# A change to a kernel

A Trainium2 kernel in raw Bass. Each change is traced through the code before it is run; then its result is given, and at the end why.

## The inputs

From the reference program:

~~~python
kernel_name = 'mk_gnn_resnorm_d4_gnn_r8_8fa63c'
~~~

The reference program's inputs, by name, type and shape:

~~~text
x: float32 [6250, 128]
src: int32 [106250]
dst: int32 [106250]
edge_attr_128: float32 [106250, 128]
edge_attr_16: float32 [106250, 16]
edge_attr_64: float32 [106250, 64]
L0_gnn_eps: float32 [4]
L0_gnn_W1: float32 [4, 128, 128]
L0_gnn_b1: float32 [4, 128]
L0_gnn_bn1_g: float32 [4, 128]
L0_gnn_bn1_b: float32 [4, 128]
L0_gnn_W2: float32 [4, 128, 128]
L0_gnn_b2: float32 [4, 128]
L0_gnn_bn2_g: float32 [4, 128]
L0_gnn_bn2_b: float32 [4, 128]
L0_gnn_obn_g: float32 [4, 128]
L0_gnn_obn_b: float32 [4, 128]
L0_gnn_ln_g: float32 [128]
L0_gnn_ln_b: float32 [128]
L0_gnn_fp_W1: float32 [128, 256]
L0_gnn_fp_b1: float32 [256]
L0_gnn_fp_ln1_g: float32 [256]
L0_gnn_fp_ln1_b: float32 [256]
L0_gnn_fp_W2: float32 [256, 128]
L0_gnn_fp_b2: float32 [128]
L0_gnn_fp_ln2_g: float32 [128]
L0_gnn_fp_ln2_b: float32 [128]
L1_gnn_W_S_w: float32 [128, 128]
L1_gnn_W_S_b: float32 [128]
L1_gnn_W_T_w: float32 [128, 128]
L1_gnn_W_T_b: float32 [128]
L1_gnn_T_w: float32 [128, 64]
L1_gnn_T_b: float32 [128]
L2_gnn_We: float32 [16, 128]
L2_gnn_be: float32 [128]
L2_gnn_W1: float32 [4, 128, 128]
L2_gnn_b1: float32 [4, 128]
L2_gnn_W2: float32 [4, 128, 128]
L2_gnn_b2: float32 [4, 128]
L2_gnn_gamma: float32 [4, 128]
L2_gnn_beta: float32 [4, 128]
L3_gnn_WQ: float32 [128, 128]
L3_gnn_WK: float32 [128, 128]
L3_gnn_WV: float32 [128, 128]
L3_gnn_WE: float32 [128, 128]
L3_gnn_bn_gamma: float32 [128]
L3_gnn_bn_beta: float32 [128]
~~~

## The kernel

This version passes the check below. Parts that the changes do not touch are left out, as marked.

~~~python
from contextlib import ExitStack
import numpy as np
import concourse.bass as bass
from concourse import mybir
F32, I32, U8, U16 = mybir.dt.float32, mybir.dt.int32, mybir.dt.uint8, mybir.dt.uint16
BF16 = mybir.dt.bfloat16
ALU, ACT = mybir.AluOpType, mybir.ActivationFunctionType
PE_E, DVE_E, SP_E = mybir.EngineType.PE, mybir.EngineType.DVE, mybir.EngineType.SP
ds = bass.ds
N, E, D = 6250, 106250, 128
P = 128
LAYERS = 4
# ... lines 13 to 20 left out
RING = 4
# ... lines 22 to 24 left out
NT = 125
NTILES = N // NT
BKT = NTILES + 1
NODES_PAD = BKT * P
UNIT = 4
GSLOTS = P * UNIT
GROUPS = ((E + (UNIT - 1) * NTILES * NTILES) // UNIT + NTILES * (P - 1)) // P + 1
# ... lines 32 to 34 left out
GROUPS = TRIPS * Q
# ... lines 36 to 39 left out
HB = 8
PIECES = 8
PGROUPS = GROUPS // PIECES
# ... lines 43 to 50 stand in the diff
SWEEPS = NBLK // SLOTS_PS
AX = A64 + 2
REC = 328
AT_EH, AT_EA, AT_A64, AT_META = 0, D, 2 * D, 2 * D + AX
MSG_W = UNIT * D
XT, HT, AC, NA, RE = range(5)
SUMS_W = D + HEADS
def weight_columns():
    at, where = 0, {}
    for name, width in (("w1", LAYERS * D), ("w2", LAYERS * D), ("v1", LAYERS * D), ("v2", LAYERS * D),
                        ("f1", 2 * D), ("f2", 2 * D), ("ws", D), ("wt", D), ("we", D), ("kv", 2 * D), ("q", D)):
# ... lines 62 to 72 left out
def feature_columns():
    names = [f"{n}{l}" for n in ("b1", "bn1_g", "bn1_b", "b2", "bn2_g", "bn2_b", "obn_g", "obn_b", "v_b1")
             for l in range(LAYERS)] + ["s_b", "bn_g", "bn_b"]
# ... lines 76 to 79 left out
def network(do):
    do("setup")
    do("buckets")
    do("scatter")
    do("metadata")
    for l in range(LAYERS):
        act = ACT.Identity if l == LAYERS - 1 else ACT.Relu
        do("edges", "sum", l)
# ... lines 88 to 94 stand in the diff
    do("to_t", XT, 2 * D, 0, AC)
    do("to_t", XT, 2 * D, D, RE)
    do("linear_nat", [(AC, "f2", 0), (RE, "f2", D)], D, "f_b2", NA, None)
# ... lines 98 to 114 stand in the diff
    do("linear_nat", [(XT, "kv", 0)], 2 * D, None, AC, "kv")
# ... lines 116 to 122 stand in the diff
    if count > 1:
        with eng.Fori(1, count) as i:
            body(i, False)
def laps(eng, count, body):
    body(0, True, False)
    with eng.Fori(1, count - 1) as i:
        body(i, False, False)
    body(count - 1, False, True)
class Chain:
    def __init__(self, eng, sem):
        self.eng, self.sem, self.n, self.base, self.k = eng, sem, 0, None, 0
    def mark(self, ins):
        ins.then_inc(self.sem, 1)
        if self.base is None:
# ... lines 137 to 139 left out
    def wait(self):
        self.eng.wait_ge(self.sem, self.n if self.base is None else self.base + self.k)
# ... lines 142 to 145 left out
        self.base, self.k = self.n + i * per, 0
    def leave(self, trips, per):
        assert self.k == per, (self.k, per)
        self.n, self.base = self.n + trips * per, None
def program(nc, A):
    ctx = ExitStack()
    with ctx:
        def sb(name, shape, dt=F32):
            return ctx.enter_context(nc.sbuf_tensor(name, shape, dt))
        def sem(name):
            return ctx.enter_context(nc.semaphore(name))
# ... lines 157 to 160 left out
        node_row = {w: nc.dram_tensor(f"node_row_{w}", [UNITS], I32) for w in "ds"}
# ... lines 162 to 170 left out
        big = sb("big", [P, 5 * NODES_PAD])
# ... lines 172 to 175 left out
        node = {w: sb(f"node_{w}", [P, GROUPS * UNIT], U8) for w in "ds"}
        unit_at = {w: sb(f"unit_at_{w}", [P, GROUPS], I32) for w in "ds"}
# ... lines 178 to 196 left out
        ps = ctx.enter_context(nc.psum_tensor("ps", [P, 8, 512], F32))
        def T(b, n=N, rows_=P):
            return big[0:rows_, b * NODES_PAD:b * NODES_PAD + n]
# ... lines 200 to 210 left out
        def part_of_big(shape, start=None):
            if start is not None:
                at[0] = start
            n = int(np.prod(shape[1:]))
            v = big[0:shape[0], at[0]:at[0] + n]
            at[0] += n
            assert at[0] <= 5 * NODES_PAD
            if len(shape) == 5:
                v = v.rearrange("p (a b c d) -> p a b c d", a=shape[1], b=shape[2], c=shape[3])
            elif len(shape) == 4:
                v = v.rearrange("p (a b c) -> p a b c", a=shape[1], b=shape[2])
            elif len(shape) == 3:
                v = v.rearrange("p (a b) -> p a b", a=shape[1])
            return v
        meta_e = part_of_big([P, COLS, 3], HT * NODES_PAD).bitcast(I32)
        tiles_of_e = part_of_big([P, 2, COLS])
        tile_f = {w: tiles_of_e[:, k, :] for k, w in enumerate("ds")}
# ... lines 228 to 236 left out
        before = part_of_big([P, P])
        ones = part_of_big([P, P])
        tab = part_of_big([BKT, 2, 2 * BKT])
# ... lines 240 to 280 left out
        meta_in = part_of_big([P, GROUPS, UNIT, 4], HT * NODES_PAD).bitcast(I32)
        pair = part_of_big([P, GROUPS, 2], AC * NODES_PAD).bitcast(I32)
        group_at = part_of_big([P, GROUPS]).bitcast(I32)
        pair_to = part_of_big([P, GROUPS]).bitcast(I32)
        pair_blank = row_b[:, 0:2, :].rearrange("p a b -> p (a b)")[:, 0:GROUPS * 8].bitcast(I32)\
            .rearrange("p (g w) -> p g w", w=2)
        att_re = part_of_big([P, Q // 2, UNIT * REC], RE * NODES_PAD)
        att_gath = gath[:, :, :].rearrange("p r f -> p (r f)")[:, 0:(Q // 2 - 1) * UNIT * REC]\
            .rearrange("p (r w) -> p r w", w=UNIT * REC)
        assert UNIT * REC <= R_AT["v_b2"]
        def att_slot(q):
            if q < Q // 2:
# ... lines 293 to 302 stand in the diff
        node_f = weights[:, 0:GROUPS * UNIT]
        oht_r = weights[:, GROUPS * UNIT:GROUPS * UNIT + 2 * GSLOTS].rearrange("p (r k e) -> p r k e", r=2, k=PER)
        assert GROUPS * UNIT + 2 * GSLOTS <= W_AT["ws"]
        vs_r = gath[:, :, :].rearrange("p r f -> p (r f)")[:, 0:RING * PER * SUMS_W]\
            .rearrange("p (r k f) -> p r k f", r=RING, k=PER)
        assert RING * PER * SUMS_W <= 6 * MSG_W
        sums_at = big[0:NT, HT * NODES_PAD:HT * NODES_PAD + NTILES * SUMS_W].rearrange("p (t f) -> p t f", f=SUMS_W)
        hots = onehot[:, :, 0:UNIT * NT].rearrange("p r (k e) -> p r k e", e=NT)
# ... lines 311 to 328 left out
        pair_in, words_made = sem("pair_in"), sem("words_made")
        stored, gathered, ea_in = (sems(k, Q) for k in ("stored", "gathered", "ea_in"))
# ... lines 331 to 337 stand in the diff
        attn_ready, score_ready, exp_done = sem("attn_ready"), sem("score_ready"), sem("exp_done")
        q_hot, q_rows = sem("q_hot"), sem("q_rows")
# ... lines 340 to 344 left out
        added = sem("added")
        ln_fifth = sem("ln_fifth")
        mm_full, mm_free = sem("mm_full"), sem("mm_free")
        act_blk = sem("act_blk")
        var_ready, std_ready = sem("var_ready"), sem("std_ready")
        stat_ready = sem("stat_ready")
        ln_part = sem("ln_part")
# ... lines 352 to 361 stand in the diff
            def do(kind, *args):
                names = [kind, (kind, args[0])] if kind == "edges" else [kind]
                if kind in ("linear", "to_nat", "to_t", "linear_nat", "norm_linear", "norm_out", "conv", "attend") \
                        or (kind == "layer_norm" and args[5] is not None):
                    names.append("blocks")
                if kind == "layer_norm" and args[2] is not None:
                    names.append("scaled")
                if kind in ("norm_linear", "norm_out", "norm_apply"):
# ... lines 370 to 376 stand in the diff
                    names.append("norms")
                n = {x: seen.get(x, 0) for x in names}
                if kind in mine:
                    if stage[0]:
                        eng.wait_ge(stage_done, stage[0])
                    mine[kind](n, *args)
                stage[0] += 1
                for x in names:
                    seen[x] = seen.get(x, 0) + 1
            network(do)
            return stage[0]
        HIDDEN_PS = 8 - SLOTS_PS
        def hid(j):
            return ps[:, SLOTS_PS + j % HIDDEN_PS, 0:BLK]
        def tiles_of(engine, which, g, count_):
            return nc.values_load_multi_w_load_instructions(
                tile_at[0:1, which, ds(g, count_)], engines=[engine], min_val=0,
# ... lines 394 to 400 stand in the diff
            if way == "attr":
                return rec[ds(g * GSLOTS, GSLOTS), AT_EA:AT_EA + D].rearrange("(p j) w -> p j w", j=UNIT)
            return msg_units[ds(g * P, P), :].rearrange("p (j w) -> p j w", j=UNIT)
        @block.sync
        def _(sp):
            def setup(n):
                for w, name in (("d", "dst"), ("s", "src")):
                    sp.dma_start(key_i[w], A[f"{name}_key"]).then_inc(keys_in, 16)
                sp.dma_start(src_v, A["src_val"]).then_inc(vals_in, 16)
                for dst, src in ((weights[:, :], A["weights"]), (feats[:, :], A["feats"]),
                                 (rows[:, :], A["rows"].partition_broadcast(P)),
                                 (attr_w[:, :], A["attr_w"]),
                                 (nat(NA), A["x"].rearrange("(t p) w -> p t w", p=NT))):
                    sp.dma_start(dst, src).then_inc(loaded, 16)
                sp.wait_ge(blank_made, 1)
                sp.dma_start(rec_units[SURE * P:UNITS + P, :].rearrange("(g p) w -> p g w", p=P),
                             blank.rearrange("p j w -> p (j w)").unsqueeze(1)
                             .to_broadcast([P, GROUPS + 1 - SURE, UNIT * REC])).then_inc(tail_blank, 16)
# ... lines 419 to 459 left out
            def metadata(n):
# ... lines 461 to 465 left out
                sp.dma_start(T(XT), A["x_t"]).then_inc(src_in, 16)
# ... lines 467 to 477 left out
            def edges(n, way, l):
# ... lines 479 to 482 left out
                def lap(i, first, last):
                    for h in range(2):
                        for q in range(Q):
                            g = i * (2 * Q) + h * Q + q
                            sp.wait_ge(evicted, base + g + 1)
                            sp.dma_start(units_of(way, g), unit_ring[:, q, :, :]).then_inc(stored[q], 16)
# ... lines 489 to 530 left out
        def _(pool):
# ... lines 532 to 547 left out
            def scatter(n):
                pool.wait_ge(last_blank, 16 * BKT)
                pool.nop(nofuse=True)
                for s in range(NTILES):
                    pool.indirect_dma_start(
                        rec_units, bass.IndirectOffsetOnAxis(ap=blank_at[0:NTILES, s:s + 1], axis=0),
                        blank[0:NTILES, :, :].rearrange("p j w -> p (j w)"), None).then_inc(unit_blank, 16)
                pool.wait_ge(unit_blank, 16 * NTILES)
# ... lines 556 to 577 left out
            def edges(n, way, l):
# ... lines 579 to 604 left out
        def _(pe):
# ... lines 606 to 635 left out
            def scatter(n):
                def lap(i, first, last_lap):
                    for q in range(RING):
# ... lines 639 to 655 left out
                        for k in range(PER):
                            c = slice(k * P, (k + 1) * P)
# ... lines 658 to 662 left out
            def edges(n, way, l):
                _, nat_row, _, _ = own[way]
                base, laps_before = n["edges"] * GROUPS, n["edges"] * TRIPS
                def rows_of(i, first, last):
                    at_ = tiles_of(PE_E, nat_row, i * Q, Q)
                    for q in range(Q):
                        g, r = i * Q + q, q % RING
                        pe.wait_ge(row_hot, base + g + 1)
                        if not (first and q < RING):
# ... lines 672 to 685 stand in the diff
                        g, r = i * Q + q, q % RING
                        pe.wait_ge(onehot_ready, base + g + 1)
                        if way == "msg":
                            pe.wait_ge(msg_ready, n["edges", way] * GROUPS + g + 1)
                        else:
                            pe.wait_ge(gathered[q], 16 * (laps_before + i + 1))
# ... lines 692 to 703 stand in the diff
            def attn(n):
                def q_of(g, q, at_):
                    pe.wait_ge(q_hot, g + 1)
                    for k in range(PER):
                        last = pe.matmul(ps[:, 6 + q % 2, k * P:(k + 1) * P], oht_r[0:NT, q % 2, k, :],
                                         big[0:NT, ds(at_ + RE * NODES_PAD, P)], start=True, stop=True)
                    last.then_inc(q_rows, 1)
                def sums(g, q):
                    pe.wait_ge(attn_hot, g + 1)
                    pe.wait_ge(attn_ready, g + 1)
                    for k in range(PER):
                        last = pe.matmul(ps[0:NT, q, 0:SUMS_W], hots[:, q, k, :], vs_r[:, q, k, :],
                                         start=k == 0, stop=k == PER - 1)
                    last.then_inc(attn_sums, 1)
                for q, at_ in enumerate(tiles_of(PE_E, NAT_D, 0, 2)):
                    q_of(q, q, at_)
                def lap(i, first, last):
                    at_ = tiles_of(PE_E, NAT_D, i * Q + 2, Q if not last else Q - 2)
# ... lines 722 to 728 left out
            def attend(n):
# ... lines 730 to 733 left out
                blocks(n, one, fixed=True, ready=lambda j: pe.wait_ge(divided, j // SLOTS_PS + 1))
            def blocks(n, one, fixed=False, ready=None):
                base = n["blocks"] * NBLK
                def sweep(i, first):
                    for s in range(SLOTS_PS):
                        if not first:
                            pe.wait_ge(mm_free, base + SLOTS_PS * i + s - SLOTS_PS + 1)
# ... lines 741 to 748 left out
            def linear(n, terms, func, bias, dst, g, b):
# ... lines 750 to 764 left out
            def to_t(n, src, w, off, dst):
                def one(j, s):
                    for k in range(2):
                        at_ = src * NODES_PAD + off + (2 * j + k) * w
                        last = pe.transpose(ps[:, s, k * NT:(k + 1) * NT],
                                            big[0:NT, at_:at_ + D],
                                            ident[0:NT, 0:NT])
                    return last
                blocks(n, one, fixed=True)
            def linear_nat(n, terms, w, bias, dst, tab):
                def one(j, s):
                    for k in range(2):
                        for t, (src, name, off) in enumerate(terms):
                            last = pe.matmul(ps[0:NT, s, k * w:(k + 1) * w], T(src)[:, j * BLK + k * NT:j * BLK + (k + 1) * NT],
                                             weight(name, off, w), start=t == 0, stop=t == len(terms) - 1)
                    return last
                blocks(n, one, fixed=True)
            def norm_linear(n, src, mid, w, bias, g, b):
                def one(j, s):
# ... lines 784 to 797 stand in the diff
                    if j % SLOTS_PS == 0:
                        if g is None:
                            pe.wait_ge(ln_part, 5 * n["layer_norm"] + j // SLOTS_PS + 1)
                        else:
                            pe.wait_ge(ln_fifth, 5 * n["scaled"] + j // SLOTS_PS + 1)
                def one(j, s):
                    for k in range(2):
                        at_ = b * NODES_PAD + (2 * j + k) * w
                        last = pe.transpose(ps[:, s, k * NT:(k + 1) * NT], big[0:NT, at_:at_ + D], ident[0:NT, 0:NT])
                    return last
                blocks(n, one, fixed=True, ready=ready)
            def conv(n, l):
                def hidden(j):
                    if j >= HIDDEN_PS:
                        pe.wait_ge(hidden_free, n["conv"] * NBLK + j - HIDDEN_PS + 1)
                    pe.matmul(hid(j), weight("v1", l * D), T(AC)[:, j * BLK:(j + 1) * BLK], start=True, stop=True)\
                      .then_inc(hidden_full, 1)
                def one(j, s):
                    if j + 1 < NBLK:
                        hidden(j + 1)
                    pe.wait_ge(hidden_free, n["conv"] * NBLK + j + 1)
# ... lines 819 to 829 left out
        def _(act):
            def buckets(n):
                for b in range(-(-COLS // P)):
# ... lines 833 to 837 left out
                    act.activation(dst_tiles_t[0:w, b % 2, :], ps[0:w, 1 + b % 2, P:2 * P], ACT.Copy).then_inc(keys_kept, 1)
# ... lines 839 to 844 left out
            def scatter(n):
                def keep_table(g, q, first):
# ... lines 847 to 849 left out
                    act.activation(tab[:, q % 2, 0:BKT], ps[0:BKT, 2, 0:BKT], ACT.Copy).then_inc(tab_kept, 1)
# ... lines 851 to 882 left out
            def edges(n, way, l):
                w = own[way][0]
                base, laps_before = n["edges"] * GROUPS, n["edges"] * TRIPS
# ... lines 886 to 889 left out
                def keep_rows(i, first, last):
                    for h in range(2):
                        for q in range(Q):
# ... lines 893 to 895 left out
                            act.activation(unit_ring[:, q, :, :], ps[:, q % RING, :].rearrange("p (k f) -> p k f", f=D),
                                           ACT.Copy).then_inc(evicted, 1)
                            if q % RING == 0 and not last:
                                act.wait_ge(row_hot, base + i * (2 * Q) + h * Q + q + RING)
                                load_rows(i + 1, (h * Q + q) // RING)
# ... lines 901 to 913 stand in the diff
                    for k in range(2 * Q // RING):
                        load_rows(0, k, own[PASSES[n["edges"] + 1]][0])
                if way == "msg":
                    with act.Fori(0, TRIPS) as i:
                        for q in range(Q):
                            act.wait_ge(msg_sum, n["edges", way] * GROUPS + Q * i + q + 1)
                            act.activation(gath[:, q, :], gath[:, q, :], ACT.Relu).then_inc(msg_ready, 1)
            def attn(n):
                def one_hots(g, q, wait):
                    if wait:
                        act.wait_ge(attn_sums, g - RING + 1)
                    for k in range(PER):
                        last = act.activation(hots[:, q, k, :], iota[:, 0:NT], ACT.Abs, scale=-1.0,
# ... lines 927 to 947 left out
            def evacuate(n, one, end):
                base = n["blocks"] * NBLK
                with act.Fori(0, SWEEPS) as i:
                    for s in range(SLOTS_PS):
                        act.wait_ge(mm_full, base + SLOTS_PS * i + s + 1)
                        one(i * SLOTS_PS + s, s).then_inc(mm_free, 1)
                if end:
                    act.wait_ge(mm_free, base + NBLK)
                    act.nop(nofuse=True).then_inc(stage_done, 1)
            def linear(n, terms, func, bias, dst, g, b):
# ... lines 958 to 965 left out
            def to_t(n, src, w, off, dst):
                evacuate(n, lambda j, s: act.activation(T(dst)[:, ds(j * BLK, BLK)], ps[:, s, 0:BLK], ACT.Copy), True)
            def apply(dst, src, func, j):
                act.activation(T(dst)[:, ds(j * BLK, BLK)], T(src)[:, ds(j * BLK, BLK)], func,
                               bias=shift[:, 0:1], scale=scale[:, 0:1]).then_inc(act_blk, 1)
            def norm_apply(n, src, dst, func, then):
                with act.Fori(0, NBLK) as j:
                    apply(dst, src, func, j)
                root(n, mv[:, 1:2])
            def norm_linear(n, src, mid, w, bias, g, b):
                with act.Fori(0, NBLK) as j:
                    apply(mid, src, ACT.Relu, j)
                root(n, mv[:, 1:2])
            FIFTH = NTILES // 5
            MOST, REST = slice(0, NT // 16 * 16), slice(NT // 16 * 16, NT)
            def store_fifth(tab, b, i):
                for p in MOST, REST:
                    act.dma_start(table[tab][ds(i * (FIFTH * NT), FIFTH * NT), :].rearrange("(t p) w -> p t w", p=NT)[p],
                                  big[p, ds(b * NODES_PAD + i * (FIFTH * D), FIFTH * D)]
                                  .rearrange("p (t w) -> p t w", w=D)).then_inc(fifth_stored, 16)
            def end_of(n, tab):
# ... lines 987 to 1002 stand in the diff
                    if not first:
                        out(i - 1)
# ... lines 1005 to 1012 stand in the diff
                def out(i):
                    if tab is not None:
                        if g is None:
                            act.wait_ge(ln_part, 5 * n["layer_norm"] + i + 1)
                        else:
                            act.wait_ge(ln_fifth, 5 * n["scaled"] + i + 1)
                        store_fifth(tab, b, i)
                    if to is not None:
                        for s in range(SLOTS_PS):
                            act.wait_ge(mm_full, base + SLOTS_PS * i + s + 1)
                            act.activation(T(to)[:, ds(s * BLK + i * (SLOTS_PS * BLK), BLK)], ps[:, s, 0:BLK],
                                           ACT.Copy).then_inc(mm_free, 1)
                def fifth(i, first):
                    for k in range(FIFTH):
                        t = big[0:NT, ds(b * NODES_PAD + k * w + i * (FIFTH * w), w)]
                        last = act.activation(t, t, ACT.Identity, bias=shift[0:NT, ds(i * FIFTH + k, 1)],
                                              scale=scale[0:NT, ds(i * FIFTH + k, 1)])
                    last.then_inc(ln_part, 1)
                    if not first:
                        out(i - 1)
                rolled(act, 5, fifth)
                out(4)
                if to is not None:
                    act.wait_ge(mm_free, base + NBLK)
                if to is not None or tab is not None:
                    end_of(n, tab)
            def conv(n, l):
                for j in range(NBLK):
                    act.wait_ge(hidden_full, n["conv"] * NBLK + j + 1)
                    act.activation(T(HT)[:, j * BLK:(j + 1) * BLK], hid(j), ACT.Silu,
                                   bias=feat(f"v_b1{l}")).then_inc(hidden_free, 1)
            def linear_nat(n, terms, w, bias, dst, tab):
                if tab is None:
                    if bias == "f_b2":
                        for p in MOST, REST:
                            act.dma_start(nat(HT)[p], A["x"].rearrange("(t p) w -> p t w", p=NT)[p]).then_inc(io_done, 16)
                    return
                for i in range(5):
                    act.wait_ge(mm_free, n["blocks"] * NBLK + SLOTS_PS * (i + 1))
                    for p in MOST, REST:
                        act.dma_start(table[tab][i * FIFTH * NT:(i + 1) * FIFTH * NT, :].rearrange("(t p) w -> p t w", p=NT)[p],
                                      nat(dst, w)[p, i * FIFTH:(i + 1) * FIFTH, :]).then_inc(io_done, 16)
# ... lines 1055 to 1063 left out
        def _(dve):
# ... lines 1065 to 1218 left out
            def edges(n, way, l):
# ... lines 1220 to 1222 left out
                def row_here(i, k):
                    dve.wait_ge(row_in[k], 16 * (n["edges"] * (TRIPS // 2) + i + 1))
# ... lines 1225 to 1227 left out
                def row_hots(i, first, last):
                    for h in range(2):
                        for q in range(Q):
                            k = (h * Q + q) // RING
                            if q % RING == 0:
                                dve.wait_ge(row_spread, n["edges"] * (GROUPS // RING) + i * SETS + k + 1)
# ... lines 1234 to 1239 left out
                            dve.tensor_scalar(hots_t[0:NT, r, :].rearrange("p (j u) -> p j u", u=P),
                                              row_b[0:NT, k, q % RING * GSLOTS:(q % RING + 1) * GSLOTS]
                                              .rearrange("p (u j) -> p j u", j=UNIT), part[0:NT, 0:1], None,
# ... lines 1243 to 1259 stand in the diff
                dve.wait_ge(rows_mm, base + GROUPS)
                if way == "sum":
                    dve.tensor_scalar(T(AC), T(XT), eps1[:, l:l + 1], None, ALU.mult)
                elif way == "msg":
# ... lines 1264 to 1270 stand in the diff
                        dve.wait_ge(seg_done, base + g - RING + 1)
                    dve.tensor_tensor(hots[:, r, :, :], iota[:, 0:NT].unsqueeze(1).to_broadcast([P, UNIT, NT]),
                                      node[w][:, ds(g * UNIT, UNIT)].unsqueeze(2).to_broadcast([P, UNIT, NT]),
                                      ALU.is_equal).then_inc(onehot_ready, 1)
                def message(i, q):
                    dve.wait_ge(gathered[q], 16 * (laps_before + i + 1))
                    dve.wait_ge(ea_in[q], 16 * (n["edges", way] * TRIPS + i + 1))
                    dve.tensor_tensor(gath[:, q, :], gath[:, q, :], ea_r[:, q, :], ALU.add).then_inc(msg_sum, 1)
                def add(g, r, at_, first):
# ... lines 1280 to 1290 stand in the diff
                one_hots(0, 0, True)
                one_hots(1, 1, True)
                if way == "msg":
                    dve.tensor_tensor(nat(NA), nat(NA), row(("v_b2", l)).unsqueeze(1).to_broadcast([NT, NTILES, D]),
# ... lines 1295 to 1297 left out
                def lap(i, first, last):
                    at_ = tiles_of(DVE_E, sum_row, i * Q, Q)
                    for q in range(Q):
# ... lines 1301 to 1303 left out
                        if way == "msg" and not (last and q >= Q - 2):
                            message(i + (q + 2) // Q, (q + 2) % Q)
                        add(g, q % RING, at_[q], first and q == 0)
# ... lines 1307 to 1312 left out
            def attn(n):
# ... lines 1314 to 1351 left out
                def lap(i, first, last):
                    ch.trip(i, Q)
                    sch.trip(i, 3 * Q)
                    if not first:
                        ch.k -= lag
                        at_ = tiles_of(DVE_E, ATT_D, i * Q - lag, Q)
                    else:
                        at_ = (0,) * lag + tuple(tiles_of(DVE_E, ATT_D, 0, Q - lag))
# ... lines 1360 to 1379 left out
                at_ = tiles_of(DVE_E, ATT_D, GROUPS - lag, lag)
# ... lines 1381 to 1384 left out
            def bn_finish(n, g, b):
# ... lines 1386 to 1391 left out
                dve.tensor_tensor(shift[:, 0:1], feat(b), mv[:, 0:1], ALU.subtract).then_inc(stage_done, 1)
            def linear(n, terms, func, bias, dst, g, b):
                if g is None:
                    return
                with dve.Fori(0, NBLK) as j:
                    dve.wait_ge(mm_free, n["blocks"] * NBLK + j + 1)
# ... lines 1398 to 1403 left out
            def norm_apply(n, src, dst, func, then):
                with dve.Fori(0, NBLK) as j:
                    dve.wait_ge(act_blk, n["applied"] * NBLK + j + 1)
                    ch.trip(j, 1)
                    ch.mark(dve.bn_stats(stats[:, ds(j * 6, 6)], T(dst)[:, ds(j * BLK, BLK)]))
                ch.leave(NBLK, 1)
                ch.wait()
                bn_finish(n, *then)
            def norm_linear(n, src, mid, w, bias, g, b):
                base = n["blocks"] * NBLK
                with dve.Fori(0, SWEEPS) as i:
                    ch.trip(i, SLOTS_PS)
                    for s in range(SLOTS_PS):
                        d = T(src)[:, ds(s * BLK + i * (SLOTS_PS * BLK), BLK)]
                        dve.wait_ge(mm_full, base + SLOTS_PS * i + s + 1)
                        dve.tensor_scalar(d, ps[:, s, 0:BLK], feat(bias), None, ALU.add).then_inc(mm_free, 1)
                        dve.wait_ge(mm_free, base + SLOTS_PS * i + s + 1)
                        ch.mark(dve.bn_stats(stats[:, ds(s * 6 + i * (SLOTS_PS * 6), 6)], d))
# ... lines 1422 to 1432 stand in the diff
                    ch.trip(i, 2 * SLOTS_PS)
                    for s in range(SLOTS_PS):
                        dve.wait_ge(mm_full, base + SLOTS_PS * i + s + 1)
                        at_ = NA * NODES_PAD + s * 2 * D + i * (SLOTS_PS * 2 * D)
                        d = big[0:NT, ds(at_, 2 * D)]
                        dve.tensor_tensor(d, d, ps[0:NT, s, 0:2 * D], ALU.add).then_inc(mm_free, 1)
                        dve.wait_ge(mm_free, base + SLOTS_PS * i + s + 1)
                        for k in range(2):
                            ch.mark(dve.bn_stats(stats[0:NT, ds((s * 2 + k) * 6 + i * (SLOTS_PS * 12), 6)],
                                                 big[0:NT, ds(at_ + k * D, D)]))
                ch.leave(SWEEPS, 2 * SLOTS_PS)
                ch.wait()
                dve.nop(nofuse=True).then_inc(stage_done, 1)
            def linear_nat(n, terms, w, bias, dst, tab):
                base = n["blocks"] * NBLK
                with dve.Fori(0, SWEEPS) as i:
                    for s in range(SLOTS_PS):
                        dve.wait_ge(mm_full, base + SLOTS_PS * i + s + 1)
                        d = big[0:NT, ds(dst * NODES_PAD + s * 2 * w + i * (SLOTS_PS * 2 * w), 2 * w)]
                        p_ = ps[0:NT, s, 0:2 * w]
                        if bias is None:
                            ins = dve.tensor_copy(d, p_)
                        else:
                            ins = dve.tensor_tensor(d.rearrange("p (t w) -> p t w", w=w),
                                                    p_.rearrange("p (t w) -> p t w", w=w),
                                                    row(bias, w).unsqueeze(1).to_broadcast([NT, 2, w]), ALU.add)
                        ins.then_inc(mm_free, 1)
# ... lines 1460 to 1466 stand in the diff
                        for k in range(NTILES // 5):
                            ch.mark(dve.bn_stats(stats[0:NT, ds(k * 6 + i * (NTILES // 5 * 6), 6)],
                                                 big[0:NT, ds(b * NODES_PAD + k * w + i * (NTILES // 5 * w), w)]))
                    ch.leave(5, NTILES // 5)
                    ch.wait()
                me, mo, se, so = (st3[:, :, k] for k in (1, 4, 2, 5))
                tot, dif, sq = (mv3[0:NT, :, k] for k in range(3))
                ch.mark(dve.tensor_tensor(tot, me, mo, ALU.add))
                ch.mark(dve.tensor_tensor(dif, me, mo, ALU.subtract))
                ch.link(dve.tensor_tensor(sq, se, so, ALU.add))
                ch.mark(dve.tensor_scalar(sq, sq, 1.0 / w, None, ALU.mult))
                ch.link(dve.scalar_tensor_tensor(dif, dif, 0.25, dif, ALU.mult, ALU.mult))
                ch.link(dve.tensor_tensor(sq, sq, dif, ALU.add))
                dve.tensor_scalar(sq, sq, EPS, None, ALU.add).then_inc(var_ready, 1)
                dve.wait_ge(std_ready, n["norms"] + 1)
                ch.link(dve.reciprocal(scale[0:NT, :], sq))
                dve.scalar_tensor_tensor(shift[0:NT, :], tot, -0.5, scale[0:NT, :], ALU.mult, ALU.mult)\
                   .then_inc(stat_ready, 1)
                k = NTILES // 5
# ... lines 1486 to 1491 stand in the diff
                    last = dve.tensor_tensor(x, x, row(h, w).unsqueeze(1).to_broadcast([NT, k, w]), ALU.add)
                    if relu:
# ... lines 1494 to 1499 stand in the diff
                    dve.nop(nofuse=True).then_inc(stage_done, 1)
            def add_(n, a, b):
# ... lines 1502 to 1504 left out
            def attend(n):
# ... lines 1506 to 1508 left out
                k = NTILES // 5
# ... lines 1510 to 1513 left out
                base = n["blocks"] * NBLK
                with dve.Fori(0, SWEEPS) as i:
                    ch.trip(i, SLOTS_PS)
                    for s in range(SLOTS_PS):
                        cols = ds(s * BLK + i * (SLOTS_PS * BLK), BLK)
                        dve.wait_ge(mm_full, base + SLOTS_PS * i + s + 1)
                        dve.tensor_tensor(T(RE)[:, cols], T(XT)[:, cols], ps[:, s, 0:BLK], ALU.add).then_inc(mm_free, 1)
                        dve.wait_ge(mm_free, base + SLOTS_PS * i + s + 1)
# ... lines 1522 to 1525 left out
            walk(dve, setup=setup, buckets=buckets, scatter=scatter, metadata=metadata,
                 edges=edges, attn_prep=attn_prep, attn=attn, linear=linear, norm_apply=norm_apply,
                 norm_linear=norm_linear, norm_out=norm_out,
                 linear_nat=linear_nat, layer_norm=layer_norm, add=add_, copy=copy, attend=attend, conv=conv)
def kernel(**inputs):
# ... lines 1531 to 1545 left out
    src, dst = g["src"], g["dst"]
    if src.dtype != np.int32:
        src, dst = src.astype(np.int32), dst.astype(np.int32)
# ... lines 1549 to 1579 left out
~~~

## The check

Each version is built for the chip and then run in the instruction-level simulator with its race detector on. The run must end, and the outputs must be finite and agree with the reference within bounds. A version can fail by a data race, a semaphore race, a deadlock, NaN or inf, wrong values, a read of memory that it has not written, or a refusal by the build. The simulator fills memory that was never written with NaN and refuses most reads of bytes that still belong to an earlier tile.

## Change 1, to the kernel above

~~~diff
--- before.py
+++ after.py
@@ -43,8 +43,10 @@
 ATRIPS = GROUPS // RING
 assert E_PAD - E <= GSLOTS and GROUPS % PIECES == 0 and GROUPS % RING == 0 and TILES * P // NT == NTILES
 MAGIC = 12582912.0
-PARTS = 4
-assert NODES_PAD % (2 * PARTS) == 0
+FIFTHS = 5
+FIFTH_W = NTILES // FIFTHS * D
+EARLY = NTILES * (D - NT)
+assert N <= NODES_PAD - EARLY
 BLK = 2 * NT
 NBLK = N // BLK
 SLOTS_PS = 5
@@ -88,7 +90,7 @@
         do("linear", [(("w1", l), AC)], ACT.Identity, f"b1{l}", HT, f"bn1_g{l}", f"bn1_b{l}")
         do("norm_linear", HT, AC, ("w2", l), f"b2{l}", f"bn2_g{l}", f"bn2_b{l}")
         do("norm_apply", HT, AC, act, (f"obn_g{l}", f"obn_b{l}"))
-        do("norm_out", AC, HT, act, None)
+        do("norm_out", AC, HT, act, l < LAYERS - 1)
     do("layer_norm", NA, D, ("ln_g", 0), ("ln_b", 0), False, AC, None, False)
     do("linear_nat", [(AC, "f1", 0)], 2 * D, "f_b1", XT, None)
     do("layer_norm", XT, 2 * D, ("f_g1", 0), ("f_h1", 0), True, None, None, False)
@@ -98,17 +100,19 @@
     do("load_x", HT)
     do("layer_norm", NA, D, ("f_g2", 0), ("f_h2", 0), True, None, None, False)
     do("add", NA, HT)
-    do("layer_norm", NA, D, None, None, False, XT, None, False)
+    do("layer_norm", NA, D, None, None, False, XT, None, False, True)
     do("edges", "attr", 0)
-    do("linear", [(("ws", 0), XT), (("wt", 0), AC), ("attr", HT)], ACT.Relu, "s_b", AC, None, None)
+    do("to_t", AC, D, 0, RE)
+    do("to_t", HT, D, 0, AC)
+    do("linear", [(("ws", 0), XT), (("wt", 0), RE), ("attr", AC)], ACT.Relu, "s_b", AC, None, None)
     do("to_nat", AC, RE)
     do("add", RE, NA)
-    do("layer_norm", RE, D, None, None, False, XT, None, False)
+    do("layer_norm", RE, D, None, None, False, XT, None, False, True)
     do("copy", NA, RE)
     for l in range(LAYERS):
         do("edges", "msg", l)
         do("conv", l)
-        do("layer_norm", NA, D, ("gamma", l), ("beta", l), False, XT if l < LAYERS - 1 else None, None, True)
+        do("layer_norm", NA, D, ("gamma", l), ("beta", l), False, XT if l < LAYERS - 1 else None, None, True, l < LAYERS - 1)
     do("add", NA, RE)
     do("layer_norm", NA, D, None, None, False, XT, None, False)
     do("linear_nat", [(XT, "q", 0)], D, None, RE, None)
@@ -116,7 +120,7 @@
     do("attn_prep")
     do("attn")
     do("attend")
-    do("norm_out", RE, HT, ACT.Identity, None)
+    do("norm_out", RE, HT, ACT.Identity, False)
     do("layer_norm", NA, D, None, None, False, None, "out", False)
 def rolled(eng, count, body):
     body(0, True)
@@ -293,10 +297,9 @@
                 return att_re[:, q, :]
             return att_gath[:, q - Q // 2, :] if q < Q - 1 else rows[:, 0:UNIT * REC]
         ea_r = part_of_big([P, Q, MSG_W], HT * NODES_PAD)
-        x_pieces = part_of_big([P, 3, NODES_PAD // 2], HT * NODES_PAD).bitcast(BF16)
-        x_rest = part_of_big([P, 2, NODES_PAD // PARTS])
         assert at[0] <= NA * NODES_PAD
-        big16 = big[:, :].bitcast(BF16)
+        upper = big[:, :].bitcast(BF16).rearrange("p (n t) -> p n t", t=2)[:, :, 1]
+        REST, LOW = HT * NODES_PAD - EARLY, AC * NODES_PAD - EARLY
         hots_t = onehot[:, :, :].bitcast(BF16)[:, :, 0:GSLOTS]
         kv_r = part_of_big([P, RING, PER, 2 * D], NA * NODES_PAD)
         eh_r = part_of_big([P, RING, PER, D])
@@ -331,7 +334,7 @@
         row_in = sems("row_in", 2 * Q // RING)
         row_hot, rows_mm, evicted = sem("row_hot"), sem("rows_mm"), sem("evicted")
         row_spread = sem("row_spread")
-        high_cut, middle_cut, rest_made, low_cut = (sem(k) for k in ("high_cut", "middle_cut", "rest_made", "low_cut"))
+        rest_made, low_cut = sem("rest_made"), sem("low_cut")
         onehot_ready, seg_done, seg_added = sem("onehot_ready"), sem("seg_done"), sem("seg_added")
         msg_sum, msg_ready = sem("msg_sum"), sem("msg_ready")
         distances = sem("distances")
@@ -352,10 +355,15 @@
         io_done = sem("io_done")
         fifth_stored = sem("fifth_stored")
         block = ctx.enter_context(nc.Block())
-        def x_part(k):
-            return big[0:NT, NA * NODES_PAD + k * (NODES_PAD // PARTS):NA * NODES_PAD + (k + 1) * (NODES_PAD // PARTS)]
-        def piece(which, k):
-            return x_pieces[0:NT, which, k * (NODES_PAD // PARTS):(k + 1) * (NODES_PAD // PARTS)]
+        def without_upper(dve, src, dst, k):
+            src, dst = (slice(b + k * FIFTH_W, b + (k + 1) * FIFTH_W) for b in (src, dst))
+            return dve.tensor_tensor(big[0:NT, dst], big[0:NT, src], upper[0:NT, src], ALU.subtract)
+        cuts = [0]
+        def cut(dve, src, k):
+            without_upper(dve, src * NODES_PAD, REST, k).then_inc(rest_made, 1)
+            cuts[0] += 1
+            dve.wait_ge(rest_made, cuts[0])
+            without_upper(dve, REST, LOW, k).then_inc(low_cut, 1)
         def walk(eng, **mine):
             seen = {}
             stage = [0]
@@ -370,7 +378,7 @@
                     names.append("applied")
                 if kind == "load_x" or kind == "linear_nat" and args[4]:
                     names.append("io")
-                if kind == "norm_out" and args[3] or kind == "layer_norm" and args[6]:
+                if kind == "layer_norm" and args[6]:
                     names.append("io_fifths")
                 if kind in ("layer_norm", "attend", "norm_linear", "norm_apply") \
                         or (kind == "linear" and args[4] is not None):
@@ -394,7 +402,7 @@
                 max_val=NTILES * SUMS_W if which == ATT_D else NODES_PAD - P,
                 skip_runtime_bounds_check_because="they are tile numbers times a width")[1]
         SUM_D, SUM_S, NAT_D, NAT_S, ATT_D = range(5)
-        own = {"sum": ("s", NAT_S, "d", SUM_D), "msg": ("s", NAT_S, "d", SUM_D), "attr": ("d", NAT_D, "s", SUM_S)}
+        own = {"sum": ("s", NAT_S, "d", SUM_D), "msg": ("s", NAT_S, "d", SUM_D), "attr": ("d", NAT_D, "s", NAT_S)}
         PASSES = ("sum",) * LAYERS + ("attr",) + ("msg",) * LAYERS
         unit_ring = gath[:, :, :].rearrange("p r (k f) -> p r k f", f=D)
         def units_of(way, g):
@@ -672,14 +680,11 @@
                             pe.wait_ge(evicted, base + g - RING + 1)
                         for j in range(UNIT):
                             c = slice(j * P, (j + 1) * P)
-                            for k in range(3):
-                                ins = pe.matmul(ps[:, r, c], hots_t[0:NT, r, c],
-                                                big16[0:NT, ds(at_[q] + (2 * HT + k) * NODES_PAD, D)],
-                                                start=k == 0, stop=k == 2)
+                            for b in (NA * NODES_PAD, REST, LOW):
+                                ins = pe.matmul(ps[:, r, c], hots_t[0:NT, r, c], upper[0:NT, ds(at_[q] + b, D)],
+                                                start=b == NA * NODES_PAD, stop=b == LOW)
                         ins.then_inc(rows_mm, 1)
-                pe.wait_ge(high_cut, PARTS * (n["edges"] + 1))
-                pe.wait_ge(middle_cut, PARTS * (n["edges"] + 1))
-                pe.wait_ge(low_cut, PARTS * (n["edges"] + 1))
+                pe.wait_ge(low_cut, FIFTHS * (n["edges"] + 1))
                 laps(pe, TRIPS, rows_of)
                 def sums(i, first, last):
                     for q in range(Q):
@@ -692,12 +697,12 @@
                         if not (first and q < RING):
                             pe.wait_ge(seg_added, base + g - RING + 1)
                         for j in range(UNIT):
-                            x = att_slot(q)[:, j * REC + AT_EA:j * REC + AT_EA + D] if way == "attr" else unit_ring[:, q, j, :]
-                            ins = pe.matmul(ps[:, RING + r, 0:NT], x, hots[:, r, j, :], start=j == 0, stop=j == UNIT - 1)
-                        if way == "attr":
-                            for j in range(UNIT):
-                                ins = pe.matmul(ps[0:AX, RING + r, P:P + NT],
-                                                att_slot(q)[:, j * REC + AT_A64:j * REC + AT_A64 + AX], hots[:, r, j, :],
+                            if way == "attr":
+                                x = att_slot(q)[:, j * REC + AT_EA:j * REC + AT_EA + D + AX]
+                                ins = pe.matmul(ps[0:NT, RING + r, 0:D + AX], hots[:, r, j, :], x,
+                                                start=j == 0, stop=j == UNIT - 1)
+                            else:
+                                ins = pe.matmul(ps[:, RING + r, 0:NT], unit_ring[:, q, j, :], hots[:, r, j, :],
                                                 start=j == 0, stop=j == UNIT - 1)
                         ins.then_inc(seg_done, 1)
                 laps(pe, TRIPS, sums)
@@ -784,14 +789,14 @@
                     return pe.matmul(ps[:, s, 0:BLK], weight(w[0], w[1] * D), T(mid)[:, ds(j * BLK, BLK)],
                                      start=True, stop=True)
                 blocks(n, one, ready=lambda j: pe.wait_ge(act_blk, n["applied"] * NBLK + j + 1))
-            def norm_out(n, src, dst, func, tab):
+            def norm_out(n, src, dst, func, then_cut):
                 def one(j, s):
                     for k in range(2):
                         last = pe.transpose(ps[0:NT, s, k * D:(k + 1) * D],
                                             T(XT)[:, j * BLK + k * NT:j * BLK + (k + 1) * NT], ident[:, :])
                     return last
                 blocks(n, one, fixed=True, ready=lambda j: pe.wait_ge(added, n["norm_out"] * NBLK + j + 1))
-            def layer_norm(n, b, w, g, h, relu, to, tab, have):
+            def layer_norm(n, b, w, g, h, relu, to, tab, have, then_cut=False):
                 if to is None:
                     return
                 def ready(j):
@@ -901,13 +906,6 @@
                 if n["edges"] == 0:
                     for k in range(2 * Q // RING):
                         load_rows(0, k)
-                cut_before = PARTS * n["edges"]
-                for k in range(PARTS + 1):
-                    if k < PARTS:
-                        act.activation(piece(0, k), x_part(k), ACT.Copy).then_inc(high_cut, 1)
-                    if k:
-                        act.wait_ge(rest_made, cut_before + k)
-                        act.activation(piece(1, k - 1), x_rest[0:NT, (k - 1) % 2, :], ACT.Copy).then_inc(middle_cut, 1)
                 laps(act, TRIPS // 2, keep_rows)
                 if n["edges"] + 1 < len(PASSES):
                     act.wait_ge(row_hot, base + GROUPS)
@@ -987,16 +985,13 @@
                 if tab is not None:
                     act.wait_ge(fifth_stored, 2 * 16 * 5 * (n["io_fifths"] + 1))
                 act.nop(nofuse=True).then_inc(stage_done, 1)
-            def norm_out(n, src, dst, func, tab):
+            def norm_out(n, src, dst, func, then_cut):
                 base = n["blocks"] * NBLK
                 def out(i):
                     for s in range(SLOTS_PS):
                         act.wait_ge(mm_full, base + SLOTS_PS * i + s + 1)
                         act.activation(big[0:NT, ds(NA * NODES_PAD + s * 2 * D + i * (SLOTS_PS * 2 * D), 2 * D)],
                                        ps[0:NT, s, 0:2 * D], ACT.Copy).then_inc(mm_free, 1)
-                    if tab is not None:
-                        act.wait_ge(mm_free, base + SLOTS_PS * i + SLOTS_PS)
-                        store_fifth(tab, NA, i)
                 def sweep(i, first):
                     for s in range(SLOTS_PS):
                         apply(dst, src, func, i * SLOTS_PS + s)
@@ -1005,8 +1000,8 @@
                 rolled(act, SWEEPS, sweep)
                 out(SWEEPS - 1)
                 act.wait_ge(mm_free, base + NBLK)
-                end_of(n, tab)
-            def layer_norm(n, b, w, g, h, relu, to, tab, have):
+                end_of(n, None)
+            def layer_norm(n, b, w, g, h, relu, to, tab, have, then_cut=False):
                 base = n["blocks"] * NBLK if to is not None else 0
                 root(n, mv3[0:NT, :, 2])
                 act.wait_ge(stat_ready, n["layer_norm"] + 1)
@@ -1243,17 +1238,11 @@
                                               ALU.is_equal).then_inc(row_hot, 1)
                             if more:
                                 spread((k + 1) % SETS)
-                cut_before = PARTS * n["edges"]
-                for k in range(PARTS + 1):
-                    if k < PARTS:
-                        dve.wait_ge(high_cut, cut_before + k + 1)
-                        if k >= 2:
-                            dve.wait_ge(low_cut, cut_before + k - 1)
-                        dve.tensor_tensor(x_rest[0:NT, k % 2, :], x_part(k), piece(0, k), ALU.subtract).then_inc(rest_made, 1)
-                    if k:
-                        dve.wait_ge(middle_cut, cut_before + k)
-                        dve.tensor_tensor(piece(2, k - 1), x_rest[0:NT, (k - 1) % 2, :], piece(1, k - 1), ALU.subtract)\
-                           .then_inc(low_cut, 1)
+                if n["edges"] == 0:
+                    for b in (REST, LOW):
+                        dve.memset(big[0:NT, b + NTILES * D:b + BKT * D], 0.0)
+                    for k in range(FIFTHS):
+                        cut(dve, NA, k)
                 row_here(0, 0)
                 spread(0)
                 laps(dve, TRIPS // 2, row_hots)
@@ -1264,7 +1253,7 @@
                     dve.tensor_copy(T(AC), T(XT))
                 else:
                     dve.memset(T(AC), 0.0)
-                    dve.memset(T(HT, NODES_PAD, AX), 0.0)
+                    dve.memset(T(HT, NODES_PAD), 0.0)
                 ch.link(dve.memset(T(AC, NODES_PAD)[:, N:], 0.0))
                 def one_hots(g, r, fresh):
                     if not fresh:
@@ -1280,11 +1269,13 @@
                     dve.wait_ge(seg_done, base + g + 1)
                     if not first:
                         dve.wait_ge(seg_added, base + g)
-                    a = big[:, ds(at_ + AC * NODES_PAD, NT)]
-                    ins = dve.tensor_tensor(a, a, ps[:, RING + r, 0:NT], ALU.add)
                     if way == "attr":
-                        z = big[0:AX, ds(at_ + HT * NODES_PAD, NT)]
-                        ins = dve.tensor_tensor(z, z, ps[0:AX, RING + r, P:P + NT], ALU.add)
+                        a, z = (big[0:NT, ds(at_ + b * NODES_PAD, w_)] for b, w_ in ((AC, D), (HT, AX)))
+                        dve.tensor_tensor(a, a, ps[0:NT, RING + r, 0:D], ALU.add)
+                        ins = dve.tensor_tensor(z, z, ps[0:NT, RING + r, D:D + AX], ALU.add)
+                    else:
+                        a = big[:, ds(at_ + AC * NODES_PAD, NT)]
+                        ins = dve.tensor_tensor(a, a, ps[:, RING + r, 0:NT], ALU.add)
                     ins.then_inc(seg_added, 1)
                 if w == "s":
                     dve.wait_ge(src_in, 16 * 3)
@@ -1422,11 +1413,20 @@
                 ch.leave(SWEEPS, SLOTS_PS)
                 ch.wait()
                 bn_finish(n, g, b)
-            def norm_out(n, src, dst, func, tab):
-                with dve.Fori(0, NBLK) as j:
-                    dve.wait_ge(act_blk, n["applied"] * NBLK + j + 1)
-                    x = T(XT)[:, ds(j * BLK, BLK)]
-                    dve.tensor_tensor(x, x, T(dst)[:, ds(j * BLK, BLK)], ALU.add).then_inc(added, 1)
+            def norm_out(n, src, dst, func, then_cut):
+                base = n["blocks"] * NBLK
+                def pieces(i):
+                    dve.wait_ge(mm_free, base + SLOTS_PS * (i + 1))
+                    cut(dve, NA, i)
+                for i in range(SWEEPS):
+                    for j in range(i * SLOTS_PS, (i + 1) * SLOTS_PS):
+                        dve.wait_ge(act_blk, n["applied"] * NBLK + j + 1)
+                        x = T(XT)[:, j * BLK:(j + 1) * BLK]
+                        dve.tensor_tensor(x, x, T(dst)[:, j * BLK:(j + 1) * BLK], ALU.add).then_inc(added, 1)
+                    if then_cut and i:
+                        pieces(i - 1)
+                if then_cut:
+                    pieces(SWEEPS - 1)
             def conv(n, l):
                 base = n["blocks"] * NBLK
                 with dve.Fori(0, SWEEPS) as i:
@@ -1460,7 +1460,7 @@
                 if tab is None:
                     dve.wait_ge(mm_free, base + NBLK)
                     dve.nop(nofuse=True).then_inc(stage_done, 1)
-            def layer_norm(n, b, w, g, h, relu, to, tab, have):
+            def layer_norm(n, b, w, g, h, relu, to, tab, have, then_cut=False):
                 if not have:
                     with dve.Fori(0, 5) as i:
                         ch.trip(i, NTILES // 5)
@@ -1486,6 +1486,8 @@
                 for i in range(5):
                     dve.wait_ge(ln_part, 5 * n["layer_norm"] + i + 1)
                     if g is None:
+                        if then_cut:
+                            cut(dve, b, i)
                         continue
                     x = nat(b, w)[:, i * k:(i + 1) * k, :]
                     ch.link(dve.tensor_tensor(x, x, row(g, w).unsqueeze(1).to_broadcast([NT, k, w]), ALU.mult))
@@ -1494,6 +1496,9 @@
                         ch.link(last)
                         last = dve.tensor_scalar(x, x, 0.0, None, ALU.max)
                     last.then_inc(ln_fifth, 1)
+                    if then_cut:
+                        dve.wait_ge(ln_fifth, 5 * n["scaled"] + i + 1)
+                        cut(dve, b, i)
                 if to is None and tab is None:
                     if g is not None:
                         dve.wait_ge(ln_fifth, 5 * n["scaled"] + 5)
~~~

### Trace

1. Hunks in order.
- Constants: `PARTS` gives way to `FIFTHS=5`, `FIFTH_W=10*128=1280`, `EARLY=50*3=150`.
- `network`: `norm_out` gets a flag and `layer_norm` a ninth argument. Two `to_t` stages follow the attr edges, and the linear reads RE and AC.
- Views: `x_pieces`, `x_rest` and `big16` go. `upper` (odd bf16 halves of `big`), `REST` and `LOW` come.
- Semaphores: `high_cut` and `middle_cut` go.
- Helpers: `without_upper`, `cut`, counter `cuts`. `io_fifths` loses `norm_out`.
- `own["attr"]`: `SUM_S` becomes `NAT_S`.
- PE `rows_of`: operands NA, REST, LOW. PE attr sums: one matmul into `ps[0:NT, RING+r, 0:D+AX]`.
- ACT: the cut loop and the fifth store in `norm_out` go.
- DVE edges: a first cut with pads, a wider memset, natural-layout adds. DVE `norm_out` and `layer_norm` cut as they go.

2. Addresses. `NODES_PAD=51*128=6528`. XT is 0, HT 6528, AC 13056, NA 19584. `REST=6378` covers 6378..12778, with its pad to 12906. `LOW=12906` covers 12906..19306, with its pad to 19434, below 19584. T(XT) ends at 6250 and T(HT) at 12778, so neither region's first 150 columns touch live data. The assert is 6250 <= 6378. REST and LOW, pads included, meet only at 12906 and do not overlap.

3. Is the split exact? The upper half of an fp32 is a truncated bf16 with 8 significant bits. `x - upper(x)` has at most 16 significant bits, and the second subtraction leaves at most 8. PE reads `upper` of NA, REST and LOW, so the three sum to x. The bf16 operand starts at an odd element with step 2, which is 2-byte aligned; the Trainium skill's SBUF page asks for element alignment. Output is fp32. Both inputs start at partition 0, so no quadrant mismatch arises.

4. `cut` order. `without_upper(NA→REST).then_inc(rest_made,1)`, then `wait_ge(rest_made, cuts[0])`, then REST→LOW. The same-engine read-after-write needs this wait, and it is there. `cuts` is a Python counter, so every call must be unrolled. The calls sit in `for k in range(FIFTHS)`, `for i in range(SWEEPS)` and `for i in range(5)`, all Python loops. Only DVE increments `rest_made`. Closed.

5. `low_cut` counts. PE waits for `5*(n+1)`. Edges 0 makes 5 itself. `norm_out` for l=0,1,2 gives 10, 15, 20 for edges 1..3. `layer_norm NA` before attr gives 25. `layer_norm RE` gives 30 for edges 5. The gamma norms l=0..2 give 35, 40, 45 for edges 6..8. The l=3 flags are False. The counts match, with no surplus.

6. Edges 5: `cut(dve, RE, i)` writes the rest and low of RE, but PE takes the high part from NA. Is NA equal to RE? `do("copy", NA, RE)` stands between. Its body is left out. The previous version read NA for the first msg pass after the same copy, and the msg pass then adds into NA with `do("add", NA, RE)` at the end, which fits NA := RE. Nothing changes RE between the norm and the copy. Closed as far as printed lines show.

7. `norm_out` overlap. Is live AC or HT overwritten? `pieces(k)` runs after `mm_free >= base+5(k+1)`. REST piece k ends at HT column `1280(k+1)-150`, while sweeps 0..k consumed HT to `1250(k+1)`. k=0: 1130 against 1250. k=2: 3690 against 3750. k=4: 6250 against 6250, equal. LOW has the same figures against AC, which ACT read before `act_blk`. Later ACT blocks start at or above `1250(k+1)`. The HT reads by DVE are finished, because `mm_free` follows `mm_full`, which follows PE's wait on `added`. PE reads T(XT) only to 6250.

8. NA in `norm_out`: ACT writes 5 blocks of 256 per sweep, 1280 columns, one `FIFTH_W`. Piece i waits for those five increments. Deadlock? ACT applies sweep 1, then `out(0)`. DVE adds sweep 1, then waits for `base+5`, which `out(0)` supplies from PE blocks 0..4, already added. A middle trip is the same. Last: `pieces(4)` waits for `base+25` and `out(4)` supplies it, needing added 25, already issued by DVE. No cycle.

9. ACT raises `stage_done` in `norm_out`, possibly before DVE finishes the last cut. Who could then touch REST or LOW? PE waits on `low_cut`. DVE writes there next only after its `rows_mm` wait. ACT's row evictions go to `gath` after `rows_mm`. The `ea_r` loads lie on HT, but they had to stay off the old pieces (6528..16320) until the row pass ended. Their wait is left out; msg passes have row reads of that area before and after the change. T(AC) and T(HT) are rewritten only after `dve.wait_ge(rows_mm, base + GROUPS)`.

10. `layer_norm` cut. With g None, the cut follows `ln_part` for that fifth. With g set, it waits for `5*n["scaled"]+i+1`, which `last.then_inc(ln_fifth,1)` just produced. HT and AC are dead in all five calls: before attr, HT was consumed by the `add` stage; before msg 0, AC was moved by `to_nat`; after `conv`, HT and AC matmuls finished with the stage. ACT writes only T(XT), to 6250.

11. NA is now read directly by PE for the whole row pass. Who writes it? The `v_b2` addition to `nat(NA)` follows the `rows_mm` wait in DVE's order. `conv` adds later. Closed.

12. Pad tile 50 (offset 6400). REST pad 12778..12906 and LOW pad 19306..19434 are memset in edges 0, issued before the cuts on the in-order DVE, whose increments PE awaits. The f1 `linear_nat` later writes XT to column 12800, touching 12778..12800. Attr sums touch AC columns beyond 6250. These values are finite, and all real nodes lie in tiles 0..49, so tile 50 reaches only padding. NA's pad was already read by the old `x_part(3)`, so it is written.

13. Edges 0: DVE now reads NA without ACT's `high_cut`. The waits on `loaded` are left out, so this ordering cannot be fully shown; DVE also uses `eps1` and `feats`, loaded or derived from the same set, and follows the stage counter.

14. Attr sums. `AT_A64 = 2*D = AT_EA+D`, so one slice of D+AX columns holds both parts. lhsT is `hots` [128,125], rhs [128,D+AX], output [125,D+AX]. AX is less than 72, since 256+AX < 328, so under 200 fp32 fit a bank. There is one start/stop group per bank. DVE adds to AC and HT at `at_`, now tile*128, at most 6400, so 6400+128 fits the slot. Both are zeroed to 6528: `T(HT, NODES_PAD)`, `T(AC)` and its tail. `seg_added` is on the second add, behind the first in DVE's queue.

15. `to_t(AC, D, 0, RE)` reads tile `2j+k` at width 128, the layout just written. RE's attribute slots are finished by then. `to_t(HT, D, 0, AC)` follows in its own stage; columns past AX are zeros, so no NaN. The linear reads T(AC) block j and overwrites block j after `mm_full`, as the former AC term did. How "attr" limits its rows is left out; the name is unchanged.

16. Names. ACT defines its own `REST` slice inside `_(act)`; `cut` and PE resolve the outer one. `io_fifths` now counts only the final `layer_norm`, matching `2*16*5*(n+1)`.

17. Weighing. No fault was met. The riskiest access is the in-place overlay of REST and LOW on HT and AC during `norm_out`, closed by `dve.wait_ge(mm_free, base + SLOTS_PS * (i + 1))` together with the 150-column shift. What remains is unseen: the `loaded` wait, the `copy` body, the wait before the `ea_r` loads and how "attr" limits its rows. The forecast is a pass.

Verdict before the run: it passes the check (chance of passing: 83 in 100).

### Result

The version passed the check. It also gave the right result on a Trainium2 chip.

## Why change 1 passed

A near version read memory that it had not written, or went out of bounds:

~~~text
RuntimeError: Attempt to read data for sbuf tensor big (id: 6) accessed memory that's uninitialized
~~~

From that version to this one:

~~~diff
--- before.py
+++ after.py
@@ -1240,4 +1240,6 @@
                                 spread((k + 1) % SETS)
                 if n["edges"] == 0:
+                    for b in (REST, LOW):
+                        dve.memset(big[0:NT, b + NTILES * D:b + BKT * D], 0.0)
                     for k in range(FIFTHS):
                         cut(dve, NA, k)
~~~

The easiest place to break is tile 50. `cut` writes five pieces of `FIFTH_W` = 1280 columns, 6400 in all, while a region has `BKT * D` = 6528. PE reads `upper[0:NT, ds(at_[q] + b, D)]`, and the printed `max_val` for these widths is `NODES_PAD - P` = 6400. A row group at that offset therefore reads 12778 to 12906 of REST and 19306 to 19434 of LOW, which no cut writes.

`dve.memset(big[0:NT, b + NTILES * D:b + BKT * D], 0.0)` fills both spans. It is issued before the cuts on the in-order DVE queue, whose `low_cut` PE awaits. The near version differs only by those two lines and ends with "sbuf tensor big (id: 6) accessed memory that's uninitialized". The message names no instruction; the reader is likely the first REST matmul on tile 50 in edges 0. The deciding rule, that unwritten bytes may as a rule not be read, comes from the check and the message.

The overlay on HT and AC holds as well: piece k ends at `1280(k+1)-150`, at most `1250(k+1)`, and waits for `mm_free`.

The trace in hindsight. The forecast was right. Step 12 decided it: it found the pads of tile 50 and the memset ahead of the cuts. Step 17 ranked the overlay above it; the near run shows the pad was a real exposure.

Step 10 is false in "ACT writes only T(XT), to 6250": ACT also rewrites `b` in place by `act.activation(t, t, ACT.Identity, ...)`. The cut follows `ln_part` for that fifth, so the order holds.

Steps 6, 9, 13 and 15 leaned on left-out lines: the `copy` body, the wait before the `ea_r` loads, the wait on `loaded`, and the row limit of "attr". The result shows no fault from any of them in the simulator, and the chip's output was right.

To carry over. When a whole-region split is replaced by pieces sized to the real tiles, compare the columns written with the largest offset the reader may take, padding tile included, and find who writes the remainder before the first read.
